# A change to a kernel

A Trainium2 kernel in raw Bass. Each change is traced through the code before it is run; then its result is given, and at the end why.

## The inputs

The reference program's inputs, by name, type and shape:

~~~text
L0_attn_x: float32 [16, 256, 128]
L0_attn_W_re0: float32 [128, 64]
L0_attn_b_re0: float32 [64]
L0_attn_W_im0: float32 [128, 64]
L0_attn_b_im0: float32 [64]
L0_attn_W_re1: float32 [128, 64]
L0_attn_b_re1: float32 [64]
L0_attn_W_im1: float32 [128, 64]
L0_attn_b_im1: float32 [64]
L0_attn_W_gate: float32 [128, 128]
L0_attn_b_gate: float32 [128]
L0_ffn_Wg: float32 [128, 8]
L0_ffn_bg: float32 [8]
L0_ffn_W1: float32 [8, 128, 512]
L0_ffn_W2: float32 [8, 512, 128]
L0_ffn_W3: float32 [8, 128, 512]
~~~

## The kernel

This version passes the check below. Parts that the changes do not touch are left out, as marked.

~~~python
from contextlib import ExitStack
import numpy as np
import concourse.bass as bass
import concourse.mybir as mybir
F32 = mybir.dt.float32
F32R = mybir.dt.float32r
BF16 = mybir.dt.bfloat16
I32 = mybir.dt.int32
U32 = mybir.dt.uint32
ALU = mybir.AluOpType
ACT = mybir.ActivationFunctionType
X = mybir.AxisListType.X
P = 128
B, S, D = 16, 256, 128
TOK = B * S
NT = TOK // P
E, K, HID = 8, 2, 512
NC = HID // P
# ... lines 19 to 21 left out
GT = 8
NG = NT // GT
GB = GT // 2
HT4 = GT // 2
ROWS = K * GT
ROW = D + 1
# ... lines 28 to 31 left out
EC = 3 * NC
EW = EC * P
DUMP = K * TOK
EPS = 1e-5
LOWEST = -3.0e38
# ... lines 37 to 56 stand in the diff
    lag = np.arange(P)[None, :] - np.arange(P)[:, None]
    for i in range(SC):
        a = complex(np.complex64(float(R_VALS[i]) * np.exp(1j * float(TH_VALS[i]))))
# ... lines 60 to 65 left out
STEPS = {
    0: (("turn", 0),), 1: (("gate", 0),), 2: (("back", 0),), 3: (("project", 1, 0),), 4: (("project", 1, 2),),
    5: (("tokens", 2, 0),), 6: (("mix", 1, 0), ("tokens", 2, 1)), 7: (("logits", 2), ("mix", 1, 1)),
    9: (("turn", 1),), 10: (("places", 2), ("gate", 1)), 11: (("back", 1),), 12: (("count", 2),),
    13: (("project", 2, 0),), 14: (("project", 2, 2),), 15: (("mix", 2, 0),), 16: (("tokens", 3, 0),),
    17: (("mix", 2, 1), ("tokens", 3, 1)), 18: (("logits", 3),), 20: (("turn", 2),), 21: (("places", 3), ("gate", 2)),
    22: (("back", 2),), 23: (("count", 3),), 24: (("project", 3, 0),), 25: (("project", 3, 2),),
    27: (("mix", 3, 0),), 28: (("mix", 3, 1),), 30: (("turn", 3),), 31: (("gate", 3),), 32: (("back", 3),),
}
STATS_AT = {2: 0, 3: 10}
NORM_AT = {2: 4, 3: 14}
# ... lines 77 to 86 stand in the diff
WARM, FILL = 52, 7
SPLIT, LAID = (0, 1, 2, 4, 3, 6), (5, 7)
PLACE = (0, 1, 2, 3, 0, 1, 2, 0)
# ... lines 90 to 99 left out
def build(nc, x, w_re0, b_re0, w_im0, b_im0, w_re1, b_re1, w_im1, b_im1, w_gate, b_gate,
          w_g, b_g, w1, w2, w3, mix, mix_sums, out):
    rows_dram = nc.dram_tensor("rows_dram", (IDLE + 2 * P, ROW), F32).ap()
    y_dram = nc.dram_tensor("y_dram", (K * TOK, D), F32).ap()
# ... lines 104 to 107 left out
    y_tiles = y_dram.rearrange("(s p n) d -> p s n d", p=P, s=K)
    w_proj, b_proj = (w_re0, w_im0, w_re1, w_im1), (b_re0, b_im0, b_re1, b_im1)
    ctx = ExitStack()
    with ctx:
        def sb(name, shape, dt):
            return ctx.enter_context(nc.sbuf_tensor(name, shape, dt))
        def sem(name):
            return ctx.enter_context(nc.semaphore(name))
        ew = sb("ew", [P, E * EC, 2, P], F32R)
# ... lines 117 to 134 left out
        ident = sb("ident", [P, P], F32)
        minus_r = sb("minus_r", [P, P], F32R)
        ones_bf = sb("ones_bf", [P, P], BF16)
        before = sb("before", [P, P], BF16)
        first_key = sb("first_key", [P, E], F32)
        region = sb("region", [P, E], F32)
# ... lines 141 to 152 left out
        ew_raw = [stage[:, 0:EW], stage[:, EW:2 * EW], tables[:, NT * D - EW:],
# ... lines 154 to 165 left out
        rows = sb("rows", [P, ROWS, ROW], F32)
        NW = 2 * NC * 2 * P
        standing = [u[:, s].rearrange("p i d -> p (i d)") for s in range(2)] + [
            mix_hi_lo[:].rearrange("p s d -> p (s d)")]
        slot_row = sb("slot_row", [P, 2, ROWS], U32)
        logits, logits2 = sb("logits", [P, GT, E], F32), sb("logits2", [P, GT, E], F32)
        key = sb("key", [P, 2, GT, E], F32)
        chosen = sb("chosen", [P, K, GT, E], F32)
        best, best_key = sb("best", [P, K, GT], F32), sb("best_key", [P, K, GT], F32)
        gap, turn_w = sb("gap", [P, GT], F32), sb("turn_w", [P, GT], F32)
        weight = sb("weight", [P, K, GT], F32)
        mask, prefix = sb("mask", [P, E, GT + 1], BF16), sb("prefix", [P, E, GT + 1], BF16)
        position = sb("position", [P, E, GT], F32)
        picked = sb("picked", [P, K, GT, E], F32)
        NMAX = max(PHASE)
        plan = sb("plan", [1, 2 * J + E], I32)
        steps = sb("steps", [1, NMAX], F32)
        count, avail, tile_end, jump, used, taken, hop = (
            sb(n, [1, E], F32) for n in ("count", "avail", "tile_end", "jump", "used", "taken", "hop"))
        base = sb("base", [1, 1], F32)
        extra, spare = sb("extra", [1, E], F32), sb("spare", [1, E], F32)
        padded, tiles_i, left_i, units_i = (sb(n, [1, E], I32) for n in ("padded", "tiles_i", "left_i", "units_i"))
        passed = sb("passed", [1, NMAX, E], F32)
        plan_f, plan_g = sb("plan_f", [1, 2, NMAX], F32), sb("plan_g", [1, NMAX], F32)
        row = sb("row", [P, TURN, ROW], F32)
        rt_hi, rt_lo = sb("row_t_hi", [P, 2 * P], F32R), sb("row_t_lo", [P, 2 * P], F32R)
        hid_t = sb("hid_t", [P, 4, HID], F32R)
        hid_t_lo = xt_hi_lo[:].rearrange("p s h d -> p (s h) d")
        banks = [ctx.enter_context(nc.psum_tensor(f"bank{i}", [P, 512], F32)) for i in range(8)]
        rt_bank = banks[4][:, 0:2 * P]
        xt_bank = [(banks[6], banks[0]), (banks[6], banks[7]), (banks[7], banks[7]), (banks[7], banks[7])]
# ... lines 197 to 203 stand in the diff
        consts_in, proj_in, mix_in = sem("consts_in"), sem("proj_in"), sem("mix_in")
        filled, made = sem("filled"), sem("made")
        split_hi, split_lo = sem("split_hi"), sem("split_lo")
        mix_hi_done, mix_lo_done = sem("mix_hi_done"), sem("mix_lo_done")
        hb_ready, hb_done = sem("hb_ready"), sem("hb_done")
        x_first, x_in = sem("x_first"), [sem(f"x_in{k}") for k in range(2)]
        w_in = [sem(f"w_in{k}") for k in range(WB)]
        w_hi_done, w_lo_done = sem("w_hi_done"), sem("w_lo_done")
        w_hi_laid, lay_ready, w_laid = sem("w_hi_laid"), sem("lay_ready"), sem("w_laid")
        xn_out = [sem(f"xn_out{k}") for k in range(2)]
        stats_done, moments_done, var_done = sem("stats_done"), sem("moments_done"), sem("var_done")
        rstd_done, nmr_done = sem("rstd_done"), sem("nmr_done")
        xn_done = [sem(f"xn_done{k}") for k in range(2)]
        xt_ready, xt_hi_done, xt_lo_done = sem("xt_ready"), sem("xt_hi_done"), sem("xt_lo_done")
        logits_ready, route = sem("logits_ready"), sem("route")
        gap_done, turn_w_done, weight_done = sem("gap_done"), sem("turn_w_done"), sem("weight_done")
        prefix_done, pos_ready, idx_done = sem("prefix_done"), sem("pos_ready"), sem("idx_done")
# ... lines 221 to 226 stand in the diff
        ht_ready, ht_hi_done, ht_lo_done = sem("ht_ready"), sem("ht_hi_done"), sem("ht_lo_done")
        gate_ready, tanh_done = sem("gate_ready"), sem("tanh_done")
        tanh_ready, gated_done = sem("tanh_ready"), sem("gated_done")
        standing_in = [sem(f"standing_in{k}") for k in range(WEIGHTS)]
        row_in = [sem(f"row_in{k}") for k in range(TURN)]
        y_out = [sem(f"y_out{k}") for k in range(TURN)]
        rt_ready, rt_hi_done, rt_lo_done = sem("rt_ready"), sem("rt_hi_done"), sem("rt_lo_done")
        a_ready, silu_done = sem("a_ready"), sem("silu_done")
        c_ready, hid_done = sem("c_ready"), sem("hid_done")
        hidt_ready, hidt_hi_done, hidt_lo_done = sem("hidt_ready"), sem("hidt_hi_done"), sem("hidt_lo_done")
        y_ready, y_done = sem("y_ready"), sem("y_done")
        tail_in, stored = sem("tail_in"), sem("stored")
        pair_in = [sem(f"pair_in{c}") for c in range(CHUNKS)]
        pool_sum_done, dve_sum_done = sem("pool_sum_done"), sem("dve_sum_done")
        sum_ready, silu2_done = sem("sum_ready"), sem("silu2_done")
        prod_done, res_done = sem("prod_done"), sem("res_done")
# ... lines 243 to 245 left out
        block = ctx.enter_context(nc.Block())
        def chunk_of(t, c):
            return t[:, c * CT:(c + 1) * CT, :].rearrange("p i d -> p (i d)")
# ... lines 249 to 254 stand in the diff
        def bank_of(j, half):
            return turning(j)[0] if half else banks[1]
        def turned_bank(j):
            return banks[7] if j == FIRST_PAIR - 1 else turning(j)[1]
        def y_bank(j):
            return banks[7] if j >= FIRST_PAIR and (j - FIRST_PAIR) % 2 == 0 else banks[3]
        def hidden(j, half):
            t = TILE[j] + half
# ... lines 263 to 265 left out
        def row_turn(j):
            return sum(TILE[i] % TURN == TILE[j] % TURN for i in range(j))
        def loaded(eng, first, n, most):
# ... lines 269 to 274 stand in the diff
        def load_results(eng, c, s):
            eng.dma_start(pair[:, s, c * CT:(c + 1) * CT, :], y_tiles[:, s, c * CT:(c + 1) * CT, :]
                          ).then_inc(pair_in[c], 16)
        @block.sync
        def _(sp):
            def normed(q):
                for half in range(2):
                    sp.wait_ge(xn_done[half], HT4 * (q + 1))
            def tokens(q):
                if q > 1:
                    normed(q - 1 if q > 2 else 0)
                    sp.wait_ge(w_lo_done, SPLIT.index(3) + 1)
                first = 0 if q else HT4
                sp.dma_start(x_of[q][:, first:], x_tiles[:, q * GT + first:(q + 1) * GT, :]
                             ).then_inc(x_in[q % 2], 16)
            def weights(e):
                k = PLACE[e]
                if k == 3:
                    normed(0)
                if e >= WB:
                    sp.wait_ge(w_lo_done, SPLIT.index(max(d for d in range(e) if PLACE[d] == k)) + 1)
                for m, w in enumerate((w1, w3)):
                    sp.dma_start(ew_raw[k][:, m * HID:(m + 1) * HID], w[e]).then_inc(w_in[k], 16)
                sp.dma_start(ew_raw[k][:, 2 * HID:EW].rearrange("p (c d) -> p c d", c=NC),
                             w2[e].rearrange("(c p) d -> p c d", p=P)).then_inc(w_in[k], 16)
            def store_normed(q):
                normed(q)
                sp.dma_start(xn_tiles[:, q * GT:(q + 1) * GT, :], xn[q % 2]).then_inc(xn_out[q % 2], 16)
            sp.dma_start(x_in_sb[:, 0:HT4], x_tiles[:, 0:HT4, :]).then_inc(x_first, 16)
            tokens(0)
            sp.dma_start(g_bias[:], b_g.partition_broadcast(P)).then_inc(consts_in, 16)
            tokens(1)
            weights(0)
            sp.dma_start(sums, mix_sums).then_inc(consts_in, 16)
            for n, b in enumerate(b_proj):
                sp.dma_start(pbias[n % 2:n % 2 + 1, (n // 2) * DP:(n // 2 + 1) * DP],
                             b.unsqueeze(0)).then_inc(consts_in, 16)
            sp.dma_start(gate_raw, w_gate).then_inc(consts_in, 16)
            sp.dma_start(gbias_raw, b_gate.unsqueeze(1)).then_inc(consts_in, 16)
# ... lines 314 to 319 left out
                weights(e)
            tokens(2)
            def tiles_at(start, n):
# ... lines 323 to 342 stand in the diff
                    for k in range(2):
# ... lines 344 to 350 stand in the diff
            for j in range(J):
                for q in (q for q, at in XN_STORE_AT.items() if at == j):
# ... lines 353 to 357 left out
                if j in OPENS:
                    rows_sent(phase_of(j))
                starts += loaded(mybir.EngineType.SP, j, 1, IDLE)
                k, n = TILE[j] % TURN, UNITS[j]
                if TILE[j] >= TURN:
                    for i in range(n):
                        sp.wait_ge(y_out[k + i], TILE[j] // TURN * 16)
                sp.dma_start(row[:, k:k + n], tiles_at(starts[j], n)).then_inc(row_in[k], 16)
                if n == 2:
                    p = j - FIRST_PAIR
                    if p == 0:
                        sp.wait_ge(gate_ready, 2 * NG)
                    if p >= WEIGHTS:
                        sp.wait_ge(c_ready, TILE[j - WEIGHTS] + 2)
                    col = loaded(mybir.EngineType.SP, J + j, 1, (E - 1) * 2 * EW)[0]
                    sp.dma_start(standing[p % WEIGHTS].bitcast(F32), flat[:, bass.ds(col, NW)].bitcast(F32)
                                 ).then_inc(standing_in[p % WEIGHTS], 16)
            all_results_out(sp)
            for c in range(CHUNKS):
                load_results(sp, c, 0)
            for c in range(CHUNKS):
                sp.wait_ge(res_done, c + 1)
                sp.dma_start(out_tiles[:, c * CT:(c + 1) * CT, :], gated[:, c * CT:(c + 1) * CT, :]
                             ).then_inc(stored, 16)
            sp.wait_ge(stored, 16 * CHUNKS)
        @block.gpsimd
        def _(pool):
# ... lines 385 to 387 left out
            pool.affine_select(out=ident[:], in_=ones, compare_op=ALU.is_equal, fill=0.0, base=0,
# ... lines 389 to 393 left out
                        pool.wait_ge(xn_done[half], HT4 * q)
                pool.tensor_tensor(rstd[:], var_eps[:], half_power[:], ALU.pow).then_inc(rstd_done, 1)
# ... lines 396 to 402 stand in the diff
                i, slot = n // K, n % K
                if n == 0:
                    pool.wait_ge(idx_done, q + 1)
                if n % HALF == 0:
                    pool.wait_ge(ids_done, 2 * q + n // HALF + 1)
                pool.wait_ge(row_done, q * ROWS + n + 1)
                at = slot * GT + i
# ... lines 410 to 416 stand in the diff
                    k = t % TURN
                    pool.indirect_dma_start(
                        out=y_dram[:, :],
                        out_offset=bass.IndirectOffsetOnAxis(ap=row[:, k, D:ROW].bitcast(U32), axis=0),
                        in_=y[:, t % YB], in_offset=None,
                        bounds_check=DUMP - 1, oob_is_err=False).then_inc(y_out[k], 16)
            inverse_deviation(0)
            pool.memset(ones_bf[:], 1.0).then_inc(filled, 1)
            pool.memset(keep_sum[:], 1.0).then_inc(filled, 1)
            pool.memset(mask[:], 0.0).then_inc(filled, 1)
# ... lines 427 to 429 left out
            pool.iota(region[:], [[REG, E]], base=0, channel_multiplier=0,
                      allow_small_or_imprecise_dtypes=True).then_inc(made, 1)
            pool.wait_ge(filled, 6)
            pool.affine_select(out=before[:], in_=ones_bf[:], compare_op=ALU.is_gt, fill=0.0, base=0,
# ... lines 434 to 438 left out
            pool.memset(used[:], 0.0).then_inc(made, 1)
            pool.memset(hop[:], float(REG)).then_inc(made, 1)
            pool.memset(base[:], 0.0).then_inc(made, 1)
            pool.memset(extra[:, 0:E - 1], float(P - 1)).then_inc(made, 1)
            pool.memset(extra[:, E - 1:], float(2 * P - 1)).then_inc(made, 1)
# ... lines 444 to 457 left out
            for j in range(J + 1):
                for t in range(TILE[j], TILE[j] + UNITS[j]) if j < J else ():
                    for q, at in SCATTER_AT.items():
                        for n in range(max(0, (t - at) * SCATTER_EACH), min(ROWS, (t - at + 1) * SCATTER_EACH)):
                            if n % HALF == 0:
                                row_ids(q, n // HALF)
# ... lines 464 to 467 left out
                for d in sent_down(j) if j < J else (J - 2, J - 1):
# ... lines 469 to 471 left out
            pool.tensor_tensor(sum_of(POOL_ADDS), chunk_of(pair[:, 0], POOL_ADDS), chunk_of(pair[:, 1], POOL_ADDS),
                               ALU.add).then_inc(pool_sum_done, 1)
        @block.scalar
        def _(act):
# ... lines 476 to 483 left out
            def weights_hi(e):
                act.wait_ge(w_in[PLACE[e]], 48 * (PLACE[:e].count(PLACE[e]) + 1))
                act.activation(ew[:, e * EC:(e + 1) * EC, 0], ew_raw[PLACE[e]].rearrange("p (c d) -> p c d", c=EC),
                               ACT.Copy).then_inc(w_hi_done, 1)
            def weights_laid(e):
# ... lines 489 to 495 stand in the diff
                if q > 1 and half == 0:
                    act.wait_ge(xn_out[q % 2], q // 2 * 16)
# ... lines 498 to 503 left out
            def projection_hi(q, first):
                for n in range(first, first + 2):
                    act.wait_ge(u_ready, q * NC + n + 1)
# ... lines 507 to 523 left out
                act.activation(turn_w[:], gap[:], ACT.Tanh, scale=0.5).then_inc(turn_w_done, 1)
            def weighted_rows(q, first, end):
                if first == 0:
# ... lines 527 to 533 stand in the diff
            def other_tables_hi():
                act.wait_ge(consts_in, 16 * N_CONSTS)
                act.activation(gate_hi[:], gate_raw, ACT.Copy).then_inc(split_hi, 1)
                act.wait_ge(made, 1)
                act.activation(minus_r[:], ident[:], ACT.Copy, scale=-1.0).then_inc(split_hi, 1)
# ... lines 539 to 547 left out
            weights_hi(0)
            other_tables_hi()
            weights_hi(1)
# ... lines 551 to 587 left out
            def hidden_hi(j):
                for half in range(UNITS[j]):
# ... lines 590 to 594 left out
                    else:
                        act.wait_ge(hidt_ready, UNITS[:j + 1].count(1))
# ... lines 597 to 636 left out
            for c in range(CHUNKS):
                act.wait_ge(sum_ready, c + 1)
                act.activation(banks[c][:], banks[c][:], ACT.Silu).then_inc(silu2_done, 1)
        @block.vector
        def _(dve):
# ... lines 642 to 650 left out
            def variance(q):
                dve.wait_ge(moments_done, q * GT + GT)
                dve.tensor_scalar(var_eps[:], moments[:, q % 2, :, 1], EPS, None, ALU.add).then_inc(var_done, 1)
# ... lines 654 to 661 left out
            def weights_lo(e):
                dve.wait_ge(w_hi_done, SPLIT.index(e) + 1)
# ... lines 664 to 666 left out
            def weights_hi(e):
                dve.wait_ge(w_in[PLACE[e]], 48 * (PLACE[:e].count(PLACE[e]) + 1))
                dve.tensor_copy(ew[:, e * EC:(e + 1) * EC, 0], ew_raw[PLACE[e]].rearrange("p (c d) -> p c d", c=EC)
                                ).then_inc(w_hi_laid, 1)
# ... lines 671 to 674 left out
            def projection_lo(q, first):
                for n in range(first, first + 2):
                    dve.wait_ge(u_hi_done, q * NC + n + 1)
# ... lines 678 to 680 left out
            def h_out(q, tb):
                if q == 0 and tb == 0:
                    dve.wait_ge(hb_done, 1)
                dve.wait_ge(h_ready, q * 2 + tb + 1)
                if q and tb == 0:
                    dve.wait_ge(gated_done, q * 2)
                    dve.wait_ge(ht_ready, q * 2)
                if q == 0:
                    dve.wait_ge(w_lo_done, SPLIT.index(3) + 1)
                dve.tensor_tensor(h.rearrange("p (b t) d -> p t b d", t=2)[:, tb],
                                  h_bank[tb][:].rearrange("p (b d) -> p b d", b=GB),
                                  h_bias[:, tb].unsqueeze(1).broadcast_to([P, GB, D]), ALU.add).then_inc(h_done, 1)
# ... lines 693 to 697 left out
            def gated_out(q):
                for half in range(2):
                    dve.wait_ge(tanh_ready, q * 2 + half + 1)
                    dve.scalar_tensor_tensor(
# ... lines 702 to 704 left out
                        op0=ALU.add, op1=ALU.mult).then_inc(gated_done, 1)
# ... lines 706 to 709 left out
            def routing(q, n):
# ... lines 711 to 738 left out
                elif n == 7:
                    chain(dve.scalar_tensor_tensor(out=logits2[:], in0=chosen[:, 0], scalar=LOWEST,
                                                   in1=logits[:], op0=ALU.mult, op1=ALU.add))
                elif n == 13:
                    chain(dve.tensor_tensor(mask[:, :, 1:GT + 1], chosen[:, 0].rearrange("p i e -> p e i"),
                                            chosen[:, 1].rearrange("p i e -> p e i"), ALU.add))
                elif n == 14:
                    chain(dve.tensor_tensor_scan(prefix[:].rearrange("p e i -> p (e i)"),
                                                 keep_sum[:].rearrange("p e i -> p (e i)"),
                                                 mask[:].rearrange("p e i -> p (e i)"), 0.0, ALU.mult, ALU.add))
                elif n == 15:
                    dve.sem_inc(prefix_done, 1)
                    dve.wait_ge(turn_w_done, q + 1)
                    if q:
                        dve.wait_ge(row_done, q * ROWS)
                    chain(dve.tensor_scalar(weight[:, 0], turn_w[:], -0.5, 0.5, ALU.mult, ALU.add))
                elif n == 16:
                    dve.sem_inc(weight_done, 1)
                    dve.tensor_scalar(weight[:, 1], turn_w[:], 0.5, 0.5, ALU.mult, ALU.add).then_inc(weight_done, 1)
                elif n == 17:
                    dve.wait_ge(pos_ready, q + 1)
                    chain(dve.tensor_tensor(position[:], pos_at[q].rearrange("p (e i) -> p e i", e=E),
# ... lines 761 to 767 stand in the diff
                                            .broadcast_to([P, K, GT, E]), ALU.mult))
# ... lines 769 to 775 stand in the diff
                                          ).then_inc(idx_done, 1)
            def then(ins):
                ins.then_inc(planning, 1)
# ... lines 779 to 785 stand in the diff
                ps = passed[:, 0:units]
                if n == 0:
                    dve.wait_ge(count_ready, g + 1)
# ... lines 789 to 795 stand in the diff
                        then(dve.tensor_copy(padded[:], count[:]))
                elif n == 2:
# ... lines 798 to 808 stand in the diff
                elif n == 6:
                    then(dve.tensor_tensor_scan(tile_end[:], keep_sum[0:1, 0, 1:E + 1], avail[:], 0.0,
                                                ALU.mult, ALU.add))
                elif n == 7:
                    then(dve.scalar_tensor_tensor(out=jump[:], in0=avail[:], scalar=-width, in1=hop[:],
                                                  op0=ALU.mult, op1=ALU.add))
                elif n == 8:
                    then(dve.tensor_tensor(ps, steps[:, 0:units].unsqueeze(2).broadcast_to([1, units, E]),
                                           tile_end[:].unsqueeze(1).broadcast_to([1, units, E]), ALU.is_ge))
                elif n == 9:
                    then(dve.tensor_reduce(plan_f[:, 1, 0:units], ps, X, ALU.add))
                elif n == 10:
                    then(dve.tensor_tensor(ps, ps, jump[:].unsqueeze(1).broadcast_to([1, units, E]), ALU.mult))
                elif n == 11:
                    then(dve.tensor_reduce(plan_f[:, 0, 0:units], ps, X, ALU.add))
                elif n == 12:
                    then(dve.scalar_tensor_tensor(out=plan_g[:, 0:units], in0=steps[:, 0:units], scalar=width,
                                                  in1=plan_f[:, 0, 0:units], op0=ALU.mult, op1=ALU.add))
                elif n == 13:
                    dve.tensor_scalar(plan[:, at:at + units], plan_g[:, 0:units], base[:], float(IDLE),
                                      ALU.add, ALU.min).then_inc(planned, 1)
# ... lines 830 to 840 stand in the diff
                                           ALU.min, ALU.mult))
                elif n == 1:
                    then(dve.tensor_tensor(used[:], used[:], taken[:], ALU.add))
                elif n == 2:
                    then(dve.tensor_tensor(used[:, 1:E], used[:, 1:E], taken[:, 0:E - 1], ALU.subtract))
                elif n == 3:
                    then(dve.tensor_scalar(base[:], used[:, 0:1], float(P), None, ALU.mult))
                elif n == 4:
                    then(dve.tensor_tensor(hop[:, 0:E - 1], used[:, 1:E], used[:, 0:E - 1], ALU.subtract))
                elif n == 5:
                    then(dve.tensor_scalar(hop[:, 0:E - 1], hop[:, 0:E - 1], float(P), float(REG),
                                           ALU.mult, ALU.add))
# ... lines 853 to 891 left out
                routing(1, n)
            weights_lo(3)
# ... lines 894 to 904 stand in the diff
                    tokens_lo(q, *part)
                elif name == "project":
                    projection_lo(q, *part)
                elif name == "mix":
                    h_out(q, *part)
# ... lines 910 to 913 left out
            def small_step(t, s):
                for n in range(s * EACH, (s + 1) * EACH):
# ... lines 916 to 921 left out
                    for g, at in PLAN_AT.items():
                        if 0 <= (t - at) * 4 * EACH + n < PLAN_STEPS:
                            planning_step(g, (t - at) * 4 * EACH + n)
                    for g, at in REST_AT.items():
# ... lines 926 to 941 left out
            def multiplied(t, bank, to):
                dve.wait_ge(silu_done, t + 1)
                dve.wait_ge(c_ready, t + 1)
                dve.tensor_tensor(to, bank[:], silu[:, t % 2], ALU.mult).then_inc(hid_done, 1)
            def hidden_lo(j):
                for half in range(UNITS[j]):
                    t = TILE[j] + half
# ... lines 949 to 952 left out
            def results(j):
                n, at = UNITS[j], TILE[j] % YB
                dve.wait_ge(y_ready, j + 1)
                for t in range(TILE[j] - YB, TILE[j] - YB + n):
                    if t >= 0:
                        dve.wait_ge(y_out[t % TURN], t // TURN * 16 + 16)
# ... lines 959 to 964 stand in the diff
                    after_step(*step)
                spread(t)
# ... lines 967 to 984 left out
                else:
                    multiplied(t, banks[1], hid[:, t % 2])
                    small_step(t, 0)
                    if j + 1 < J:
# ... lines 989 to 999 left out
            results(J - 1)
            dve.wait_ge(tail_in, 32 * PARTS)
            def pair_added(c):
                dve.wait_ge(pair_in[c], 32)
                dve.tensor_tensor(sum_of(c), chunk_of(pair[:, 0], c), chunk_of(pair[:, 1], c), ALU.add
                                  ).then_inc(dve_sum_done, 1)
            for c in range(CHUNKS):
# ... lines 1007 to 1009 left out
                dve.scalar_tensor_tensor(out=banks[c][:], in0=banks[c][:], scalar=0.5,
                                         in1=chunk_of(gated, c), op0=ALU.mult, op1=ALU.mult).then_inc(prod_done, 1)
                dve.wait_ge(prod_done, c + 1)
                dve.tensor_tensor(chunk_of(gated, c), banks[c][:], chunk_of(x_all, c), ALU.add
                                  ).then_inc(res_done, 1)
        @block.tensor
        def _(pe):
            def product(to, lhs, rhs, first=True, last=True):
                (a_hi, a_lo), (b_hi, b_lo) = lhs, rhs
                pe.matmul(to, a_hi, b_hi, start=first, stop=False, skip_group_check=True)
                pe.matmul(to, a_hi, b_lo, start=False, stop=False, skip_group_check=True)
                return pe.matmul(to, a_lo, b_hi, start=False, stop=last, skip_group_check=True)
            def tokens_t(q, half):
                pe.wait_ge(xn_done[half], HT4 * (q + 1))
                if q:
# ... lines 1025 to 1031 stand in the diff
            def group_logits(q):
                if q == 0:
                    pe.wait_ge(split_lo, 1)
                else:
                    pe.wait_ge(xt_lo_done, 2 * q + 2)
                for i in range(GT):
# ... lines 1038 to 1041 left out
                    pe.matmul(to, xt_hi[:, half, at:at + P], route_hi_lo[:], start=True, stop=False,
                              skip_group_check=True)
                    mm = pe.matmul(to[:, 0:E], xt_lo[:, half, at:at + P], route_hi_lo[:, 0:E], start=False,
                                   stop=True, skip_group_check=True)
# ... lines 1046 to 1058 stand in the diff
                    pe.wait_ge(split_lo, 2)
                for n in range(first, first + 2):
                    p = PAIRS[n]
                    if q and n < 2:
                        pe.wait_ge(gated_done, 2 * (q - 1) + n + 1)
                    elif q:
                        pe.wait_ge(u_lo_done, NC * q + n - 1)
# ... lines 1066 to 1079 left out
            def mixing(q, tb):
# ... lines 1081 to 1085 left out
                pe.wait_ge(u_lo_done, (q + 1) * NC)
# ... lines 1087 to 1111 left out
            def tanh_back(q):
                for half in range(2):
                    pe.wait_ge(tanh_done, q * 2 + half + 1)
                    for i in range(HT4):
                        t = pe.transpose(gate_bank[half][:, i * P:(i + 1) * P],
                                         tanh_t[:, 2 * q + half, i * P:(i + 1) * P], ident[:])
                    t.then_inc(tanh_ready, 1)
            def step(name, q, *part):
# ... lines 1120 to 1125 left out
                elif name == "count":
# ... lines 1127 to 1137 left out
            def low_parts(e):
                n = LAID.index(e)
                pe.wait_ge(w_hi_laid, n + 1)
# ... lines 1141 to 1153 stand in the diff
                for _ in range(n):
                    pe.transpose(banks[3][:, 0:P], ident[:], ident[:])
            busy(WARM)
# ... lines 1157 to 1174 left out
            low_parts(7)
            def transpose_row(j):
                pe.wait_ge(row_in[TILE[j] % TURN], 16 * row_turn(j) + 16)
                if j:
                    pe.wait_ge(rt_lo_done, j)
                else:
                    pe.wait_ge(count_seen, 1)
                for i in range(UNITS[j]):
                    mm = pe.transpose(rt_bank[:, i * P:(i + 1) * P], row[:, TILE[j] % TURN + i, 0:D], ident[:])
                mm.then_inc(rt_ready, 1)
            def chunks(col, c):
                w = flat[:, bass.ds(col + 2 * c * P, 2 * NC * P)].rearrange("p (c s d) -> p c s d", s=2, d=P)
                return w[:, :, 0], w[:, :, 1]
            def second_bank_free(j):
                if j and UNITS[j - 1] == 1:
                    pe.wait_ge(hid_done, TILE[j])
                elif j:
                    pe.wait_ge(hidt_lo_done, TILE[j] - 1)
            def up(j, col):
                a_bank = turning(j)[0]
                if j:
                    pe.wait_ge(silu_done, TILE[j])
                for c, bank, ready in ((0, a_bank, a_ready), (NC, banks[1], c_ready)):
# ... lines 1198 to 1200 left out
                    to = bank[:].rearrange("p (c d) -> p c d", c=NC)
# ... lines 1202 to 1204 left out
            def up_turned(w, first, bank):
                for i in range(2):
                    hi, lo = (w[:, (2 * (first + i) + s) * P:(2 * (first + i) + s + 1) * P] for s in range(2))
                    to = bank[:, i * 2 * P:(i + 1) * 2 * P]
                    pe.matmul(to, hi, rt_hi[:], start=True, stop=False, skip_group_check=True)
                    pe.matmul(to, hi, rt_lo[:], start=False, stop=False, skip_group_check=True)
                    mm = pe.matmul(to, lo, rt_hi[:], start=False, stop=True, skip_group_check=True)
                return mm
            def up_half(j, half):
                t, p = TILE[j], j - FIRST_PAIR
                w = standing[p % WEIGHTS]
                first, third = turning(j)
                if half == 0:
                    pe.wait_ge(standing_in[p % WEIGHTS], p // WEIGHTS * 16 + 16)
# ... lines 1219 to 1221 left out
                    up_turned(w, NC, banks[1]).then_inc(c_ready, 1)
                else:
                    if j > FIRST_PAIR:
# ... lines 1225 to 1227 left out
                    up_turned(w, NC + 2, first).then_inc(c_ready, 1)
            def transpose_hidden(j):
                t, bank = TILE[j], turned_bank(j)
                pe.wait_ge(hid_done, t + 1)
# ... lines 1232 to 1238 stand in the diff
            def down(j, col):
                n = UNITS[j]
                pe.wait_ge(hidt_lo_done, TILE[j] + n)
                if j:
                    pe.wait_ge(y_done, j - 1 if j >= FIRST_PAIR else j)
                w = [flat[:, bass.ds(col + 2 * (2 * NC + c) * P, 2 * P)] for c in range(NC)]
                for i in range(n):
                    to = y_bank(j)[:, i * 2 * D:(i + 1) * 2 * D]
                    for c in range(NC):
                        hi, lo = hidden(j, c // 2 if n == 2 else 0)
                        at = (c % 2 * 2 + i if n == 2 else c) * P
                        pe.matmul(to, hi[:, at:at + P], w[c], start=(c == 0), stop=False, skip_group_check=True)
                        mm = pe.matmul(to[:, 0:D], lo[:, at:at + P], w[c][:, 0:D], start=False,
                                       stop=(c == NC - 1), skip_group_check=True)
                mm.then_inc(y_ready, 1)
            pe.wait_ge(u_lo_done, NC)
            transpose_row(0)
            pe.wait_ge(w_lo_done, E - len(LAID))
            pe.wait_ge(w_laid, 3 * len(LAID))
            columns = []
            def column(j):
                columns.extend(loaded(mybir.EngineType.PE, J + j, 1, (E - 1) * 2 * EW))
# ... lines 1261 to 1267 stand in the diff
                    up_half(j, 0)
                    if alone:
                        transpose_hidden(j - 1)
# ... lines 1271 to 1276 left out
                if follows:
                    if j + 1 not in OPENS:
# ... lines 1279 to 1286 left out
            transpose_hidden(J - 1)
            down(J - 2, columns[J - 2])
            down(J - 1, columns[J - 1])
            def lay(values, c, first=False, last=False):
                return pe.matmul(banks[c][:], ident[:], values, start=first, stop=last, skip_group_check=True)
            pe.wait_ge(y_done, J)
            pe.wait_ge(gated_done, 2 * NG)
# ... lines 1294 to 1296 left out
            for c in range(CHUNKS):
                if c in SUMS:
                    if c == POOL_ADDS:
                        pe.wait_ge(pool_sum_done, 1)
                    else:
                        pe.wait_ge(dve_sum_done, list(DVE_ADDS.values()).index(c) + 1)
# ... lines 1303 to 1323 left out
~~~

## The check

Each version is built for the chip and then run in the instruction-level simulator with its race detector on. The run must end, and the outputs must be finite and agree with the reference within bounds. A version can fail by a data race, a semaphore race, a deadlock, NaN or inf, wrong values, a read of memory that it has not written, or a refusal by the build. The simulator fills memory that was never written with NaN and refuses most reads of bytes that still belong to an earlier tile. The race detector takes semaphore waits and drains, with what follows from them, as order. Queue order serves between TensorE's matmuls and transposes, except in the row-tile case below; on another engine it does not order a compute instruction's write after an earlier compute instruction's read, whatever the distance. It also counts as data races, when nothing orders them, two engines on one PSUM bank and 32-partition quadrant, reads included; two matmuls from different row tiles of one tiling mode into one bank and quadrant; and two Pool instructions in which different Q7 cores both read or both write the same 16 partitions, the cores being counted from each operand's start partition. A wait on an engine's compute instruction covers its earlier compute instructions. Most reads of SBUF or PSUM bytes last written under another tensor's name are refused, padding included.

## Change 1, to the kernel above

~~~diff
--- before.py
+++ after.py
@@ -37,20 +37,22 @@
 R_VALS = np.linspace(0.999, 0.9, SC)
 TH_VALS = np.linspace(0.01, 1.0, SC)
 MOST = K * TOK // P + E - 1
-SURE = [-(-(K * GT * P * (g + 1) - E * (P - 1)) // P) for g in range(NG - 1)]
+KNOWN = [6] + [GT * (g + 1) for g in range(NG - 1)]
+SURE = [-(-(K * P * n - E * (P - 1)) // P) for n in KNOWN]
+LONE = len(KNOWN)
 FULL = [min(n, 34) for n in SURE]
 PAIRS, REST = (MOST - FULL[-1] - (E - 1)) // 2, E - 1
 PHASE = [b - a for a, b in zip([0] + FULL, FULL)] + [PAIRS, REST]
-WIDTH = [1] * (NG - 1) + [2, 1]
-OPENS = [sum(PHASE[:g]) for g in range(NG + 1)]
+WIDTH = [1] * LONE + [2, 1]
+OPENS = [sum(PHASE[:g]) for g in range(LONE + 2)]
 UNITS = [w for n, w in zip(PHASE, WIDTH) for _ in range(n)]
 J = len(UNITS)
 TILE = [sum(UNITS[:j]) for j in range(J)]
 TILES = sum(UNITS)
 TURN, YB = 12, 8
-FIRST_PAIR, WEIGHTS = OPENS[NG - 1], 3
+FIRST_PAIR, WEIGHTS = OPENS[LONE], 3
 def phase_of(j):
-    return max(g for g in range(NG + 1) if OPENS[g] <= j)
+    return max(g for g in range(LONE + 2) if OPENS[g] <= j)
 def mixing_tables():
     blocks = np.zeros((P, SC, 2, 2, P), np.float64)
     sums = np.zeros((2, SC, S), np.float64)
@@ -77,10 +79,10 @@
 ROUTE_AT = {2: 8, 3: 19}
 ROWS_AT = {2: 11, 3: 22}
 SCATTER_AT = {2: 12, 3: 23}
-PLAN_AT = {1: 3, 2: 14, 3: 25, 4: 31}
-REST_AT = {0: 0, 1: 7, 2: 18, 3: 29}
+PLAN_AT = {1: 1, 2: 4, 3: 14, 4: 25, 5: 31}
+REST_AT = {0: 0, 1: 3, 2: 7, 3: 18, 4: 29}
 ROWS_EACH, SCATTER_EACH, EACH = 2, 2, 2
-HALF = ROWS // 2
+HALF, EARLY = ROWS // 2, K * KNOWN[0]
 ROUTE_STEPS, PLAN_STEPS, REST_STEPS = 20, 16, 6
 CHOSEN, PAUSE = 17, 14
 Y_EARLY = 3
@@ -197,7 +199,8 @@
         route_bank = [banks[4]] + [banks[7]] * (NG - 1)
         logits_at = [b[:, 0:2 * GT * E] for b in route_bank]
         pos_at = [b[:, 2 * GT * E:3 * GT * E] for b in route_bank]
-        count_at = [b[:, 3 * GT * E:3 * GT * E + E] for b in route_bank]
+        count_at = [banks[4][:, 2 * P + E * n:2 * P + E * (n + 1)] for n in range(2)] + [
+            b[:, 3 * GT * E:3 * GT * E + E] for b in route_bank[1:]]
         h_bank = ht_bank = gate_bank = banks[5:7]
         u_bank = [banks[0:4]] + [(banks[5], banks[6], banks[5], banks[6])] * (NG - 1)
         PAIRS = (2, 3, 0, 1)
@@ -221,6 +224,7 @@
         carry_done, count_ready, count_seen = sem("carry_done"), sem("count_ready"), sem("count_seen")
         ids_done, row_done = sem("ids_done"), sem("row_done")
         sent = [[sem(f"sent{q}_{half}") for half in range(2)] for q in range(NG)]
+        sent_late = sem("sent0_late")
         planning, planned, pad_out = sem("planning"), sem("planned"), sem("pad_out")
         u_ready, u_hi_done, u_lo_done = sem("u_ready"), sem("u_hi_done"), sem("u_lo_done")
         h_ready, h_done = sem("h_ready"), sem("h_done")
@@ -249,6 +253,8 @@
         def sum_of(c):
             return pair_sum[:, SUMS.index(c)]
         flat = ew[:].rearrange("p c s d -> p (c s d)")
+        def laid_bank(e, m):
+            return banks[(3 * LAID.index(e) + m) % 4]
         def turning(j):
             n = UNITS[:j].count(2) % 2
             return banks[2 * n], banks[2 - 2 * n]
@@ -269,6 +275,13 @@
             return nc.values_load_multi_w_load_instructions(
                 plan[0:1, first:first + n], engines=[eng], min_val=0, max_val=most,
                 skip_runtime_bounds_check_because="the plan is clamped to this range on the chip")[1]
+        def sent_by(q, n):
+            return sent_late if q == 0 and n >= EARLY else sent[q][n // HALF]
+        def half_sent(eng, q, half):
+            late = ROWS - EARLY if q == 0 and half else 0
+            eng.wait_ge(sent[q][half], 16 * (HALF - late))
+            if late:
+                eng.wait_ge(sent_late, 16 * late)
         def all_results_out(eng):
             for k in range(TURN):
                 eng.wait_ge(y_out[k], 16 * ((TILES - 1 - k) // TURN + 1))
@@ -323,20 +336,24 @@
                 return rows_dram[bass.ds(start, n * P), :].rearrange("(t p) w -> p t w", p=P)
             pad_rows = pad_row[:].unsqueeze(1).broadcast_to([P, 2, ROW])
             def rows_sent(g):
-                if g == NG:
+                if g > LONE:
                     sp.wait_ge(planned, 2 * (g + 1) + 1)
                     return
-                if g == NG - 1:
+                if g == LONE:
                     sp.wait_ge(filled, 1)
                     sp.wait_ge(made, 5)
                     sp.dma_start(tiles_at(IDLE, 2), pad_rows).then_inc(pad_out, 16)
-                    sp.wait_ge(planned, 2 * NG + 1)
+                    sp.wait_ge(planned, 2 * LONE + 3)
                     for start in loaded(mybir.EngineType.SP, 2 * J, E, IDLE - 2 * P):
                         sp.dma_start(tiles_at(start, 2), pad_rows).then_inc(pad_out, 16)
                     sp.wait_ge(pad_out, 16 * (E + 1))
                 sp.wait_ge(planned, 2 * (g + 1))
-                for half in range(2):
-                    sp.wait_ge(sent[g][half], 16 * HALF)
+                if g == 0:
+                    sp.wait_ge(sent[0][0], 16 * HALF)
+                    sp.wait_ge(sent[0][1], 16 * (EARLY - HALF))
+                else:
+                    for half in range(2):
+                        half_sent(sp, g - 1, half)
             def load_tail(part):
                 n = slice(part * PART, (part + 1) * PART)
                 if part == 0:
@@ -344,7 +361,7 @@
                         sp.wait_ge(xn_out[k], 16 * (NG // 2))
                     sp.wait_ge(row_done, ROWS * NG)
                     sp.wait_ge(gated_done, 2 * NG)
-                    sp.wait_ge(c_ready, TILE[OPENS[NG]])
+                    sp.wait_ge(c_ready, TILE[OPENS[LONE + 1]])
                 sp.dma_start(x_all[:, n, :], x_tiles[:, n, :]).then_inc(tail_in, 16)
                 sp.dma_start(xn_all[:, n, :], xn_tiles[:, n, :]).then_inc(tail_in, 16)
             starts = []
@@ -396,7 +413,7 @@
             def row_ids(q, half):
                 n = half * HALF
                 if q:
-                    pool.wait_ge(sent[q - 1][half], 16 * HALF)
+                    half_sent(pool, q - 1, half)
                 pool.iota(rows[:, n:n + HALF, D].bitcast(U32), [[1, GT // 2], [TOK, K]], base=q * GT + n // K,
                           channel_multiplier=NT).then_inc(ids_done, 1)
             def scatter_row(q, n):
@@ -410,7 +427,7 @@
                 pool.indirect_dma_start(
                     out=rows_dram[:, :],
                     out_offset=bass.IndirectOffsetOnAxis(ap=slot_row[:, q % 2, at:at + 1], axis=0),
-                    in_=rows[:, n], in_offset=None).then_inc(sent[q][n // HALF], 16)
+                    in_=rows[:, n], in_offset=None).then_inc(sent_by(q, n), 16)
             def scatter_result(j):
                 pool.wait_ge(y_done, j + 1)
                 for t in range(TILE[j], TILE[j] + UNITS[j]):
@@ -489,7 +506,7 @@
                 for m in range(3):
                     act.wait_ge(lay_ready, 3 * LAID.index(e) + m + 1)
                     at = e * EC + m * NC
-                    act.activation(ew[:, at:at + NC, 1], banks[m][:].rearrange("p (c d) -> p c d", c=NC),
+                    act.activation(ew[:, at:at + NC, 1], laid_bank(e, m)[:].rearrange("p (c d) -> p c d", c=NC),
                                    ACT.Copy).then_inc(w_laid, 1)
             def normed(q, half):
                 act.wait_ge(nmr_done, q + 1)
@@ -527,7 +544,7 @@
                     act.wait_ge(weight_done, q * 2 + 2)
                 for n in range(first, end):
                     if q and n % HALF == 0:
-                        act.wait_ge(sent[q - 1][n // HALF], 16 * HALF)
+                        half_sent(act, q - 1, n // HALF)
                     i, slot = n // K, n % K
                     act.activation(rows[:, n, 0:D], xn[q % 2][:, i], ACT.Copy,
                                    scale=weight[:, slot, i:i + 1]).then_inc(row_done, 1)
@@ -761,7 +778,7 @@
                                             region[:].unsqueeze(2).broadcast_to([P, E, GT]), ALU.add))
                 elif n == 18:
                     if q:
-                        dve.wait_ge(count_ready, q)
+                        dve.wait_ge(count_ready, q + 1)
                     dve.tensor_copy(mask[:, :, 0], prefix[:, :, GT]).then_inc(carry_done, 1)
                     chain(dve.tensor_tensor(picked[:], chosen[:],
                                             position[:].rearrange("p e i -> p i e").unsqueeze(1)
@@ -769,7 +786,7 @@
                 elif n == 19:
                     if q > 1:
                         for half in range(2):
-                            dve.wait_ge(sent[q - 2][half], 16 * HALF)
+                            half_sent(dve, q - 2, half)
                     dve.wait_ge(carry_done, q + 1)
                     with nc.allow_low_precision(reason="a whole number below 2^24, summed in float32"):
                         dve.tensor_reduce(slot_row[:, q % 2], picked[:].rearrange("p s i e -> p (s i) e"), X, ALU.add
@@ -779,7 +796,7 @@
                 done[0] += 1
             def planning_step(g, n):
                 units, at, width = PHASE[g], OPENS[g], float(WIDTH[g] * P)
-                if g == NG and n < 3:
+                if g > LONE and n < 3:
                     return
                 if n > 0:
                     dve.wait_ge(planning, done[0])
@@ -789,7 +806,7 @@
                     then(dve.tensor_copy(count[:], count_at[g][0:1, :]))
                 elif n == 1:
                     dve.sem_inc(count_seen, 1)
-                    if g == NG - 1:
+                    if g == LONE:
                         dve.wait_ge(made, 14)
                         then(dve.tensor_tensor(padded[:], count[:], extra[:], ALU.add))
                     else:
@@ -798,11 +815,11 @@
                     then(dve.tensor_scalar(tiles_i[:], padded[:], 7, None, ALU.arith_shift_right))
                 elif n == 3:
                     then(dve.tensor_tensor(left_i[:], tiles_i[:], used[:], ALU.subtract))
-                elif n == 4 and g == NG:
+                elif n == 4 and g > LONE:
                     then(dve.tensor_tensor(units_i[:], left_i[:], spare[:], ALU.subtract))
                 elif n == 4:
                     then(dve.tensor_scalar(units_i[:], left_i[:], WIDTH[g] - 1, None, ALU.arith_shift_right))
-                elif n == 5 and g == NG:
+                elif n == 5 and g > LONE:
                     then(dve.tensor_scalar(avail[:], units_i[:], 0.0, None, ALU.max))
                 elif n == 5:
                     then(dve.tensor_copy(avail[:], units_i[:]))
@@ -830,11 +847,11 @@
                 elif n == 14:
                     dve.tensor_scalar(plan[:, J + at:J + at + units], plan_f[:, 1, 0:units], float(E - 1),
                                       float(2 * EW), ALU.min, ALU.mult).then_inc(planned, 1)
-                elif g == NG - 1:
+                elif g == LONE:
                     dve.tensor_tensor(plan[:, 2 * J:], count[:], region[0:1, :], ALU.add).then_inc(planned, 1)
             def plan_rest(g, n):
                 if n == 0:
-                    dve.wait_ge(planned, 2 * (g + 1) + (g == NG - 1))
+                    dve.wait_ge(planned, 2 * (g + 1) + (g == LONE))
                 dve.wait_ge(planning, done[0])
                 if n == 0:
                     then(dve.tensor_scalar(taken[:], tile_end[:], float(PHASE[g]), float(WIDTH[g]),
@@ -894,11 +911,9 @@
             weights_hi(5)
             for n in range(CHOSEN, ROUTE_STEPS):
                 routing(1, n)
-            weights_hi(7)
-            h_out(0, 0)
-            h_out(0, 1)
             for n in range(PLAN_STEPS):
                 planning_step(0, n)
+            weights_hi(7)
             weights_lo(6)
             def after_step(name, q, *part):
                 if name == "tokens":
@@ -959,6 +974,8 @@
                 dve.tensor_reduce(y[:, at:at + n], y_bank(j)[:, 0:n * 2 * D].rearrange("p (t a d) -> p t d a", t=n, a=2),
                                   X, ALU.add).then_inc(y_done, 1)
             row_lo(0)
+            h_out(0, 0)
+            h_out(0, 1)
             for j in range(J):
                 t, alone = TILE[j], j and UNITS[j - 1] == 1
                 for step in steps_after(t - 1):
@@ -1025,7 +1042,7 @@
                     pe.wait_ge(xt_lo_done, 2 * q + (half if q > 1 else 0))
                 if q > 1:
                     pe.wait_ge(idx_done, q)
-                    pe.wait_ge(count_seen, q)
+                    pe.wait_ge(count_seen, q + 1)
                 for i in range(HT4):
                     t = pe.transpose(xt_bank[q][half][:, i * P:(i + 1) * P], xn[q % 2][:, half * HT4 + i], ident[:])
                 t.then_inc(xt_ready, 1)
@@ -1046,13 +1063,16 @@
                 mm.then_inc(logits_ready, 1)
             def places(q):
                 pe.wait_ge(prefix_done, q + 1)
+                if q == 0:
+                    pe.matmul(count_at[0], ones_bf[:], prefix[:, :, KNOWN[0]], start=True, stop=True,
+                              skip_group_check=True).then_inc(count_ready, 1)
                 to = pos_at[q].rearrange("p (e i) -> p e i", e=E)
                 pe.matmul(to, before[:], mask[:, :, 1:GT + 1], start=True, stop=False, skip_group_check=True)
                 pe.matmul(to, ones_bf[:], prefix[:, :, 0:GT], start=False, stop=True, skip_group_check=True
                           ).then_inc(pos_ready, 1)
             def count_rows(q):
                 pe.wait_ge(carry_done, q + 1)
-                pe.matmul(count_at[q], ones_bf[:], mask[:, :, 0], start=True, stop=True, skip_group_check=True
+                pe.matmul(count_at[q + 1], ones_bf[:], mask[:, :, 0], start=True, stop=True, skip_group_check=True
                           ).then_inc(count_ready, 1)
             def projection(q, first):
                 if q == 0:
@@ -1141,13 +1161,13 @@
                 if n == 0:
                     pe.wait_ge(u_lo_done, NC)
                     pe.wait_ge(split_hi, 4)
-                else:
-                    pe.wait_ge(w_laid, 3 * n)
                 for m in range(3):
-                    pe.matmul(banks[m][:], ident[:], ew_raw[PLACE[e]][:, m * HID:(m + 1) * HID], start=True, stop=False,
+                    if 3 * n + m >= 4:
+                        pe.wait_ge(w_laid, 3 * n + m - 3)
+                    pe.matmul(laid_bank(e, m)[:], ident[:], ew_raw[PLACE[e]][:, m * HID:(m + 1) * HID], start=True, stop=False,
                               skip_group_check=True)
                     at = e * EC + m * NC
-                    pe.matmul(banks[m][:].rearrange("p (c d) -> p c d", c=NC), minus_r[:], ew[:, at:at + NC, 0],
+                    pe.matmul(laid_bank(e, m)[:].rearrange("p (c d) -> p c d", c=NC), minus_r[:], ew[:, at:at + NC, 0],
                               start=False, stop=True, skip_group_check=True).then_inc(lay_ready, 1)
             pe.wait_ge(made, 1)
             def busy(n):
@@ -1232,7 +1252,7 @@
                 pe.wait_ge(hidt_lo_done, t)
                 if j == FIRST_PAIR - 1:
                     pe.wait_ge(idx_done, NG)
-                    pe.wait_ge(count_seen, NG)
+                    pe.wait_ge(count_seen, NG + 1)
                 for c in range(NC):
                     mm = pe.transpose(bank[:, c * P:(c + 1) * P], hid[:, t % 2, c * P:(c + 1) * P], ident[:])
                 mm.then_inc(hidt_ready, 1)
@@ -1261,7 +1281,7 @@
             for j in range(J):
                 t, alone, follows = TILE[j], j and UNITS[j - 1] == 1, j + 1 < J
                 if j in OPENS:
-                    pe.wait_ge(planned, 2 * (phase_of(j) + 1) + (phase_of(j) >= NG - 1))
+                    pe.wait_ge(planned, 2 * (phase_of(j) + 1) + (phase_of(j) >= LONE))
                     column(j)
                 pe.wait_ge(rt_lo_done, j + 1)
                 if UNITS[j] == 2:
~~~

### Trace

1. Hunks in order.
- Constants: `KNOWN`, `LONE` add a planning phase over the first 6 tiles of group 0; `PLAN_AT`, `REST_AT` gain a key; `EARLY`.
- `count_at`: entries 0 and 1 in `banks[4]`; later entries shift by one.
- New `sent_late`, `laid_bank`, `sent_by`, `half_sent`.
- SP: `rows_sent`, `load_tail` use `LONE`; phase g waits for group g-1.
- Pool, ACT, DVE: `sent` waits become `half_sent`; ACT reads `laid_bank`.
- DVE: `count_ready` wait q+1; `NG` tests become `LONE`; `planning_step(0)` moves before `weights_hi(7)`; `h_out(0, *)` moves after `row_lo(0)`.
- PE: `count_seen` waits +1; new matmul in `places(0)`; `count_rows` writes `count_at[q + 1]`; `low_parts` rotates over four banks; `planned` test uses `LONE`.

2. Constants. NG=4, KNOWN=[6,8,16,24], LONE=4. SURE = ceil((256n-1016)/128) = [5,9,25,41]; FULL=[5,9,25,34]; module-level PAIRS=(71-34-7)//2=15. PHASE=[5,4,16,9,15,7], OPENS=[0,5,9,25,34,49], J=56, TILES=71. The earlier PHASE was [9,16,9,15,7], so J, TILE, NMAX=16 and all SBUF sizes stay. EARLY=12, HALF=8.

3. `sent` counts for q=0. Rows 0..7 raise `sent[0][0]` to 128, rows 8..11 raise `sent[0][1]` to 64, rows 12..15 raise `sent_late` to 64. `rows_sent(0)` waits 128 and 16*(12-8)=64; `half_sent(eng, 0, 1)` waits 16*(8-4)=64 and 64. Every wait is the full total, which meets the rule in the Trainium skill, "DMA: Bandwidth & Descriptors", that only the full count means landed. With `i = n // K`, rows 0..11 are tiles 0..5.

4. Does phase 0 load only landed rows? `prefix[:, :, 6]` is column 0 (zeros from `pool.memset(mask[:], 0.0)`) plus columns 1..6, so per-expert counts of tiles 0..5. Position is `before` times the tile's mask plus `ones_bf` times `prefix[..., 0:GT]`: earlier tiles first. Rows of tiles 0..5 fill positions 0..count-1; tiles 6, 7 land at count or above. Phase 0 takes floor(count/128) full tiles per expert; the sum is at least ceil((1536-1016)/128)=5. The loads cover rows below count, the late scatters rows above. These are disjoint DRAM bytes as far as the data-dependent addresses go.

5. New matmul operands. `ones_bf` and `prefix` are both BF16, the moving pattern [P, 8] with step 9; `mask[:, :, 0]` has the same form in `count_rows`. Output is columns 256:264 of `banks[4]`, fp32. `prefix` is written by step 14 under its own name and covered by `pe.wait_ge(prefix_done, q + 1)`. It is overwritten by routing(1) step 14; DVE has by then waited `pos_ready` 1 at routing(0) step 17, raised by a later PE instruction.

6. Written-bits in bank 4. The new `start=True` clears bits only; the following `before` matmul starts again and writes 128:192. Data in 256:264 stays readable, per the Trainium skill, "PSUM — Partial Sum Buffer". `rt_bank` is 0:256, so neither count is overwritten.

7. `count_ready` and `count_seen`. Increments: `places(0)` gives 1, `count_rows(q)` gives q+2. `planning_step(g, 0)` waits g+1 and reads `count_at[g]`: g=1 reads 264:272 from `count_rows(0)`, g=4 reads bank 7 from `count_rows(3)`. Routing step 18 waits q+1, that is `count_rows(q-1)` done before `mask[:, :, 0]` is rewritten. `count_seen` reaches 5 (g=0..4; g=5 returns early); waits of q+1 and NG+1=5 match. `planned`: two per phase, three at g=4, so 11 and then 13; `rows_sent(4)` waits 11, `rows_sent(5)` 13; PE waits 11 and 13. All are reachable.

8. Bank 4 between engines, planning 0. DVE reads `count_at[0][0:1]` after routing(1) ends. PE writers of bank 4: `places(0)`, `count_rows(0)`, `transpose_row`. Routing(1) step 18 now waits `count_ready` 2, covering `count_rows(0)`. `transpose_row(0)` waits `count_seen` 1, raised after `dve.wait_ge(planning, done[0])`. Ordered on both sides.

9. Bank 4, planning 1. This read is new: before the change only phase 0 read a count from bank 4, ahead of the loop. `PLAN_AT[1]=1`, so `(t - 1)*8 + n == 0` at t=1, in `small_step(1, 0)`, which follows `multiplied(1, banks[1], ...)`. There DVE reads partition 0, columns 264:272 of bank 4, quadrant 0. In the same trip PE runs `transpose_row(j+1)` into `banks[4][:, 0:128]` on all quadrants, and ACT presumably copies `rt_hi` out of it. Does anything keep them apart? `multiplied(1)` waits `c_ready` 2, from `up(1)`, which covers PE work up to there, `transpose_row(1)` included. `transpose_row(2)` waits `row_in` and `rt_lo_done` 2; that is raised by `row_lo(1)`, which PE needs before `up(1)` and DVE therefore issues before `multiplied(1)`. The count read comes after it in DVE's program, so `rt_lo_done` 2 does not cover it. `count_seen` is waited only in the branch j=0, with value 1. If `transpose_row(2)` is issued after `up(1)` finishes, PE has no printed wait on the read; if it is issued between the two halves of `up(1)` or before, `c_ready` 2 covers the PE write, but ACT's read for row 2 then has no printed order with it. The position of `transpose_row(j+1)` lies under `if follows:`, after the `up` calls, in lines 1279 to 1286, left out. No hunk adds a wait for `count_seen` 2 except `tokens_t(2)`, which waits 3 at step 5, too late for row 2. Bank and quadrant are shared although columns differ: a conflict.

10. Timing of the other plans. Planning 1 runs t=1,2; rest 1 at t=3; planning 2 at t=4,5; phase 1 opens at j=5, phase 2 at j=9. `tokens_t(2)` at step 5 needs `count_seen` 3, raised at t=4. Rest 0 at t=0 precedes planning 1, so `used`, `hop`, `base` are current. No cycle appears.

11. `laid_bank`. Expert 5 uses banks 0,1,2; expert 7 uses 3,0,1. Use 4 (bank 0) waits `w_laid` 1, use 5 waits 2, which are ACT's reads of those banks. Bank 3 holds `u_bank[0][3]`, freed by `u_lo_done` NC at n=0; `busy` transposes into it are in PE queue order. The loop waits `w_laid` 6 before any `up`.

12. Moved `h_out(0, *)`. PE's `mixing(0)` placement is left out. If it precedes `transpose_row(0)`, `h_ready` is already raised. `turn 0` at step 0 needs `h_done`, which DVE gives right after `row_lo(0)`. The reads are of banks 5 and 6, whose next writes follow `h_done` in lines left out. `low_parts(7)` waits `w_hi_laid` 2, after planning 0, which needs only earlier PE work.

13. Weighing. Counts, values and space close. The open fault is step 9: DVE's read of `count_at[1]` in bank 4 during trip 1, with no printed semaphore ordering it against the row transpose or its evacuation in the same bank and quadrant. The surrounding loop lines are left out, which leaves room for an order through them. The forecast is a data race on PSUM bank 4.

Verdict before the run: it fails with a data race (chance of passing: 42 in 100).

### Result

The version failed with a data race.

~~~text
PsumBankConflict: PSUM bank conflict (core 0): DVE READ(bank4) and the earlier PE WRITE(bank4) both use PSUM bank 4, partitions 0-31, and nothing orders them: the earlier instruction is PE instruction #213 and engine DVE is only synchronized with PE instructions through #212.
Prior Instruction I-3900 :  PE Matmult wait:S[rt_lo_done]>=2 out=[dt.float32@bank4_set:[[512, 128], [1, 128]]] in=[dt.float32@ident_set:[[128, 128], [1, 128]], dt.float32@row_set+258:[[1548, 128], [1, 128]]] start_tensor_calc=True stop_tensor_calc=True is_transpose=True tile_size=(128, 128) tile_position=(0, 0)  update:S[rt_ready]++1
Current Instruction I-2491 : DVE TensorCopy wait:S[count_ready]>=2 out=[dt.float32@count_set:[[8, 1], [1, 8]]] in=[dt.float32@bank4_set+264:[[512, 1], [1, 8]]]  update:S[planning]++1
~~~

## Trying a fix

Step 9 found it: the PE write, instruction #213, is `transpose_row(2)`, which waited only for `rt_lo_done` 2; the DVE TensorCopy, which waited for `count_ready` 2, is planning 1's read of `count_at[1]` at bank4+264. A repair can hold row 2's transpose until `count_seen` 2; ACT's copy then follows it.

~~~diff
--- before.py
+++ after.py
@@ -1200,4 +1200,6 @@
                 else:
                     pe.wait_ge(count_seen, 1)
+                if j == PLAN_AT[1] + 1:
+                    pe.wait_ge(count_seen, 2)
                 for i in range(UNITS[j]):
                     mm = pe.transpose(rt_bank[:, i * P:(i + 1) * P], row[:, TILE[j] % TURN + i, 0:D], ident[:])
~~~

`count_seen` reaches 2 only after DVE's copy has completed, so row 2's transpose follows the read, and later rows follow in queue order. `multiplied(1)` needs only `up(1)`, which the message places before the transpose, and `row_lo(2)` likely follows `small_step(1, 0)`, so no cycle should form. The remaining risk is a second fault that this one hid, such as bank 7 around planning 2 at t=4. Chance of passing: 82 in 100.

The patched version passed the check.

The run confirms that waiting for `count_seen` 2 closes the race and that no deadlock or second fault follows in the check; the patched version was not run on a chip. The patch cures the fault and gives up the overlap of row 2's transpose with planning 1's copy. Making that copy before `transpose_row(0)` is another place to mend. "waited only for" overlooks `row_in`; "needs only" overlooks `silu_done`. `row_lo(2)` was placed by guess, since its line is left out.

## Why change 1 failed

The rule that decides the case is in the Trainium skill, "PSUM — Partial Sum Buffer": two engines must not use one bank and quadrant unordered, even at different columns.

In the kernel before the change, the wait on `count_seen` at j=0 sufficed: the only count read from bank 4 came before the loop.

On a chip the run could go wrong: by that page, if the two accesses overlap in time, they raise `PSUM_COLLISION` and the read can return wrong counts (not run).

The trace in hindsight. Step 9 decided it and named the reported pair. The list of PE writers of bank 4 in step 8 is incomplete: `logits_at[0]` lies in bank 4 too, and at the end `lay` writes each `banks[c]`. The logits feed the routing that `places(0)` waits for, so they come earlier; `lay` comes after the wait for `y_done` J, so later than the count reads. The order that step 8 finds still holds. Step 9 names `tokens_t(2)` as the only other wait on `count_seen` in the hunks; `tokens_t(3)` and `transpose_hidden` wait on it too, but later still, so its finding stands. The result settles the doubt of steps 9 and 13: no left-out line orders the pair, and the transpose falls outside what DVE has waited for. The alternative pair in step 9, "ACT presumably copies `rt_hi`", was a guess and is not the one reported. Steps 5, 10 and 12 rested on left-out lines: the order of routing(0) and routing(1), the loop placement, and the position of `mixing(0)`. The patched version leaves the lines of steps 3, 4, 11 and 12 alone, and it passed. The trace named no second fault, and the run of the patched version showed none.

To carry over. When a change adds a PSUM access or moves one into a loop, list every other engine's access to that bank and quadrant in all trips that no wait keeps apart from it, whatever the columns. Check that a guard written for the first trip only, such as `count_seen` at j=0, still covers the new access.
